# A change to a kernel

A Trainium2 kernel in Tile. Each change is traced through the code before it is run; then its result is given, and at the end why.

## The inputs

From the reference program:

~~~python
kernel_name = 'mk_adj_preln_d2_adj_512_089c84'
def setup_inputs(seed: int = 0):
    np.random.seed(seed)
    _w = jnp.asarray
    def _rec_inputs():
        import jax
        import jax.numpy as jnp
        _gk = jax.random.key(seed)
        x = -0.0005207 + 1.001 * jax.random.normal(jax.random.fold_in(_gk, 1), (4096, 512), jnp.float32)
        _w = (1.0 + jnp.arange(4096, dtype=jnp.float32)) ** -0.5
        _w = _w / _w.mean()
        _pij = jnp.clip(0.00195312 * _w[:, None] * _w[None, :], 0.0, 1.0)
        _a = jax.random.uniform(jax.random.fold_in(_gk, 2), (4096, 4096)) < _pij
        _a = jnp.logical_or(_a, jnp.swapaxes(_a, -1, -2))
        _a = jnp.logical_or(_a, jnp.eye(4096, dtype=bool))
        _af = _a.astype(jnp.float32)
        _af = _af * jax.random.uniform(jax.random.fold_in(_gk, 3), (4096, 4096), jnp.float32, 0.05, 5.41998)
        adj = _af
        return x, adj
    x, adj = _rec_inputs()
    def _L0_gnn_setup():
        import jax, jax.numpy as jnp
        import numpy as np
        N = 4096
        DIM_IN = 512
        DIM_Q = 512
        DIM_K = 512
        N_GRAPHS = 32
        key = jax.random.key(seed)
        ks = jax.random.split(key, 9)
        x = jax.random.normal(ks[0], (N, DIM_IN), dtype=jnp.float32)
        b = jax.random.normal(ks[1], (N, N), dtype=jnp.float32)
        edge_encoding = jax.random.normal(ks[2], (N, N), dtype=jnp.float32)
        ptr = jnp.arange(N_GRAPHS + 1, dtype=jnp.int64) * (N // N_GRAPHS)
        s_in = 1.0 / np.sqrt(DIM_IN)
        Wq = jax.random.normal(ks[3], (DIM_Q, DIM_IN), dtype=jnp.float32) * s_in
        bq = jnp.zeros((DIM_Q,), dtype=jnp.float32)
        Wk = jax.random.normal(ks[4], (DIM_K, DIM_IN), dtype=jnp.float32) * s_in
        bk = jnp.zeros((DIM_K,), dtype=jnp.float32)
        Wv = jax.random.normal(ks[5], (DIM_K, DIM_IN), dtype=jnp.float32) * s_in
        bv = jnp.zeros((DIM_K,), dtype=jnp.float32)
        return {'x': x, 'b': b, 'edge_encoding': edge_encoding, 'ptr': ptr, 'Wq': Wq, 'bq': bq, 'Wk': Wk, 'bk': bk, 'Wv': Wv, 'bv': bv}
    _L0_gnn_all = _L0_gnn_setup()
    _L0_gnn_in = {k: v for k, v in _L0_gnn_all.items() if k in ('ptr', 'Wq', 'bq', 'Wk', 'bk', 'Wv', 'bv', )}
    del _L0_gnn_all
    def _L1_gnn_setup():
        import jax, jax.numpy as jnp
        import numpy as np
        N = 4096
        IN = 512
        H = 8
        D = 64
        EDGE_PROB = 0.01
        key = jax.random.key(seed)
        kx, ka, kw, ko, kd = jax.random.split(key, 5)
        x = jax.random.normal(kx, (N, IN), dtype=jnp.float32)
        adj = (jax.random.uniform(ka, (N, N)) < EDGE_PROB).astype(jnp.float32)
        adj = jnp.maximum(adj, jnp.eye(N, dtype=jnp.float32))
        W = jax.random.normal(kw, (H, IN, D), dtype=jnp.float32) * (1.0 / np.sqrt(IN))
        a_origin = jax.random.normal(ko, (H, D), dtype=jnp.float32) * 0.1
        a_dst = jax.random.normal(kd, (H, D), dtype=jnp.float32) * 0.1
        return {'x': x, 'adj': adj, 'W': W, 'a_origin': a_origin, 'a_dst': a_dst}
    _L1_gnn_all = _L1_gnn_setup()
    _L1_gnn_in = {k: v for k, v in _L1_gnn_all.items() if k in ('W', 'a_origin', 'a_dst', )}
    del _L1_gnn_all
    return {
        "x": x,
        "adj": adj,
        "L0_gnn_ptr": _L0_gnn_in["ptr"],
        "L0_gnn_Wq": _L0_gnn_in["Wq"],
        "L0_gnn_bq": _L0_gnn_in["bq"],
        "L0_gnn_Wk": _L0_gnn_in["Wk"],
        "L0_gnn_bk": _L0_gnn_in["bk"],
        "L0_gnn_Wv": _L0_gnn_in["Wv"],
        "L0_gnn_bv": _L0_gnn_in["bv"],
        "L1_gnn_W": _L1_gnn_in["W"],
        "L1_gnn_a_origin": _L1_gnn_in["a_origin"],
        "L1_gnn_a_dst": _L1_gnn_in["a_dst"],
    }
~~~

## The kernel

This version passes the check below.

~~~python
from contextlib import ExitStack
import concourse.bass as bass
import concourse.tile as tile
from concourse import mybir
from concourse.bass import ds, ts
from concourse.masks import make_identity
from concourse._compat import with_exitstack
F32 = mybir.dt.float32
BF16 = mybir.dt.bfloat16
FP8 = mybir.dt.float8e4
I32 = mybir.dt.int32
AF = mybir.ActivationFunctionType
ALU = mybir.AluOpType
AX = mybir.AxisListType
PSUM = bass.MemoryType.PSUM
DRAM = bass.MemoryType.DRAM
P = 128
N = 4096
D = 512
NT = N // P
KC = D // P
H = 8
HD = D // H
G = 2
HW = D // 2
EW = HW + 6
EN = HW + 5
NEG = -1.0e6
EPS = 1e-5
SCALE = float(D) ** -0.5
BIG_T = 40.0
ACCEPT = 1.5e-18
@with_exitstack
def kernel_body(
    ctx: ExitStack,
    tc: tile.TileContext,
    x: bass.AP,
    adj: bass.AP,
    ptr: bass.AP,
    wqT: bass.AP,
    bq: bass.AP,
    wkT: bass.AP,
    bk: bass.AP,
    wvT: bass.AP,
    bv: bass.AP,
    w1: bass.AP,
    a_dst: bass.AP,
    out: bass.AP,
):
    nc = tc.nc
    NPTR = ptr.shape[1]
    const = ctx.enter_context(tc.tile_pool(name="const", bufs=1))
    dram = ctx.enter_context(tc.tile_pool(name="dram", bufs=1, space=DRAM))
    small = ctx.enter_context(tc.tile_pool(name="small", bufs=3))
    work = ctx.enter_context(tc.tile_pool(name="work", bufs=2))
    at_d = dram.tile([NT, P, NT, P], FP8, name="at_d")
    ident = const.tile([P, P], F32, name="ident")
    make_identity(nc, ident)
    ident_b = const.tile([P, P], BF16, name="ident_b")
    nc.vector.tensor_copy(ident_b, ident)
    neghalf = const.tile([P, 1], F32, name="neghalf")
    nc.gpsimd.memset(neghalf, -0.5)
    bq_sb = const.tile([P, KC], F32, name="bq_sb")
    nc.sync.dma_start(bq_sb, bq)
    bk_sb = const.tile([P, KC], F32, name="bk_sb")
    nc.sync.dma_start(bk_sb, bk)
    bv_sb = const.tile([P, D], F32, name="bv_sb")
    nc.sync.dma_start(bv_sb, bv.to_broadcast([P, D]))
    xs = const.tile([P, NT, D], F32, name="xs")
    def load_x(i0, n):
        nc.sync.dma_start(
            xs[:, i0 : i0 + n, :],
            x[i0 * P : (i0 + n) * P, :].rearrange("(t p) d -> p t d", p=P),
        )
    load_x(0, G)
    gid = const.tile([P, NT], F32, name="gid")
    flag_i = const.tile([1, 1], I32, name="flag_i")
    with tc.tile_pool(name="graphs", bufs=1) as gp:
        ptr_i = gp.tile([P, NPTR], I32, name="ptr_i")
        nc.sync.dma_start(ptr_i, ptr.to_broadcast([P, NPTR]))
        ptr_f = gp.tile([P, NPTR], F32, name="ptr_f")
        nc.vector.tensor_copy(ptr_f, ptr_i)
        pos_i = gp.tile([P, NT], I32, name="pos_i")
        nc.gpsimd.iota(pos_i, pattern=[[P, NT]], base=0, channel_multiplier=1)
        pos = gp.tile([P, NT], F32, name="pos")
        nc.vector.tensor_copy(pos, pos_i)
        cmp = gp.tile([P, NT, NPTR], F32, name="cmp")
        pos_b = pos[:, :, None].to_broadcast([P, NT, NPTR])
        ptr_b = ptr_f[:, None, :].to_broadcast([P, NT, NPTR])
        nc.vector.tensor_tensor(cmp, pos_b, ptr_b, ALU.is_ge)
        nc.vector.tensor_reduce(gid, cmp, AX.X, ALU.add)
        begins = gp.tile([1, NT, NPTR], F32, name="begins")
        nc.vector.tensor_tensor(begins, pos_b[0:1], ptr_b[0:1], ALU.is_equal)
        has = gp.tile([1, NT], F32, name="has")
        nc.vector.tensor_reduce(has, begins, AX.X, ALU.max)
        tiled = gp.tile([1, 1], F32, name="tiled")
        nc.vector.tensor_reduce(tiled, has[:, 1:], AX.X, ALU.min)
        nc.vector.tensor_copy(flag_i, tiled)
    graphs_in_tiles = nc.values_load(flag_i[0:1, 0:1], min_val=0, max_val=1)
    def norm_relu_T(ps_pool, src, dst):
        stats = small.tile([P, 6], F32, name="stats")
        nc.vector.bn_stats(stats, src)
        mv = small.tile([P, 2], F32, name="mv")
        nc.vector.bn_aggr(mv, stats)
        ve = small.tile([P, 1], F32, name="ve")
        nc.gpsimd.tensor_scalar(ve, mv[:, 1:2], EPS, None, ALU.add)
        rstd = small.tile([P, 1], F32, name="rstd")
        nc.gpsimd.tensor_tensor(rstd, ve, neghalf, ALU.pow)
        hn = work.tile([P, D], F32, name="hn")
        nc.vector.tensor_scalar(hn, src, mv[:, 0:1], rstd, ALU.subtract, ALU.mult)
        pt = ps_pool.tile([P, KC, P], F32, name="pt")
        for k in range(KC):
            nc.tensor.transpose(pt[:, k, :], hn[:, ts(k, P)], ident)
        nc.scalar.activation(dst, pt, AF.Relu)
    def mask_T(ps_pool, pool, a, i):
        at8 = pool.tile([P, NT, P], FP8, name="at8")
        for half in range(2):
            a01 = pool.tile([P, N // 2], BF16, name="a01")
            nc.vector.tensor_scalar(a01, a[:, ts(half, N // 2)], 0.0, None, ALU.is_gt)
            for q in range(2):
                pa = ps_pool.tile([P, 8, P], BF16, name="pa")
                for c in range(8):
                    nc.tensor.transpose(pa[:, c, :], a01[:, ts(8 * q + c, P)], ident_b)
                dst = at8[:, ts(2 * half + q, 8), :]
                if q == 0:
                    nc.scalar.activation(dst, pa, AF.Copy, saturate=False)
                else:
                    nc.vector.tensor_copy(dst, pa, saturate=False)
        nc.gpsimd.dma_start(at_d[ds(i, 1)].rearrange("o p t q -> (o p) t q"), at8)
    def scores(pool, ps, same, a, s):
        w = ps.shape[1]
        qk = pool.tile([P, w], F32, name="qk")
        nc.vector.scalar_tensor_tensor(qk, ps, SCALE, same, ALU.mult, ALU.mult)
        nc.vector.scalar_tensor_tensor(qk, a, 2.0, qk, ALU.mult, ALU.add)
        f = pool.tile([P, w], F32, name="f")
        nc.vector.tensor_scalar(f, same, 1.0 - NEG, NEG, ALU.mult, ALU.add)
        nc.vector.tensor_tensor(s, qk, f, ALU.mult)
    def load_weight(pool, src, name):
        t = pool.tile([P, KC, D], F32, name=name)
        nc.sync.dma_start(t, src.rearrange("(k p) m -> p k m", p=P))
        return t
    def projections(sb, ps_t, ps_p, wq, wk, wv, g):
        hT = sb.tile([P, KC, G * P], F32, name="hT")
        for t in range(G):
            norm_relu_T(ps_t, xs[:, G * g + t, :], hT[:, :, ts(t, P)])
        qT = sb.tile([P, KC, G * P], F32, name="qT")
        kT = sb.tile([P, KC, G * P], F32, name="kT")
        for dst, w, b in ((qT, wq, bq_sb), (kT, wk, bk_sb)):
            for m in range(KC):
                pp = ps_p.tile([P, D], F32, name="pp")
                for k in range(KC):
                    nc.tensor.matmul(
                        pp[:, : G * P], w[:, k, ts(m, P)], hT[:, k, :],
                        start=(k == 0), stop=(k == KC - 1),
                    )
                nc.scalar.activation(
                    dst[:, m, :], pp[:, : G * P], AF.Identity, bias=b[:, m : m + 1]
                )
        v = sb.tile([P, G, D], F32, name="v")
        for t in range(G):
            pp = ps_p.tile([P, D], F32, name="pp")
            for k in range(KC):
                nc.tensor.matmul(
                    pp, hT[:, k, ts(t, P)], wv[:, k, :], start=(k == 0), stop=(k == KC - 1)
                )
            nc.vector.tensor_add(v[:, t, :], pp, bv_sb)
        return qT, kT, v
    with tc.If(graphs_in_tiles > 0) as branch:
        with (
            tc.tile_pool(name="w0", bufs=1) as wp,
            tc.tile_pool(name="adj0", bufs=3) as ap,
            tc.tile_pool(name="sb0", bufs=2) as sb,
            tc.tile_pool(name="ps_t0", bufs=2, space=PSUM) as ps_t,
            tc.tile_pool(name="ps_p0", bufs=2, space=PSUM) as ps_p,
            tc.tile_pool(name="ps_a0", bufs=2, space=PSUM) as ps_a,
            tc.tile_pool(name="ps_s0", bufs=2, space=PSUM) as ps_s,
        ):
            wq = load_weight(wp, wqT, "wq")
            wk = load_weight(wp, wkT, "wk")
            wv = load_weight(wp, wvT, "wv")
            for g in range(NT // G):
                if g + 1 < NT // G:
                    load_x(G * (g + 1), G)
                qT, kT, v = projections(sb, ps_t, ps_p, wq, wk, wv, g)
                for t in range(G):
                    i = G * g + t
                    a = ap.tile([P, N], F32, name="a")
                    nc.sync.dma_start(a, adj[ts(i, P), :])
                    mask_T(ps_a, sb, a, i)
                    others = [(0, i * P)] if i else []
                    if i + 1 < NT:
                        others.append(((i + 1) * P, N))
                    pss = ps_s.tile([P, 2, P], F32, name="pss")
                    nc.tensor.matmul(
                        pss[:, 1, :], gid[:, i : i + 1].to_broadcast([P, P]), ident,
                        start=True, stop=True,
                    )
                    for k in range(KC):
                        nc.tensor.matmul(
                            pss[:, 0, :], qT[:, k, ts(t, P)], kT[:, k, ts(t, P)],
                            start=(k == 0), stop=(k == KC - 1),
                        )
                    same = sb.tile([P, P], F32, name="same")
                    nc.vector.tensor_scalar(
                        same, pss[:, 1, :], gid[:, i : i + 1], None, ALU.is_equal
                    )
                    s = sb.tile([P, P], F32, name="s")
                    scores(sb, pss[:, 0, :], same, a[:, ts(i, P)], s)
                    least = small.tile([P, 2], F32, name="least")
                    for n, (c0, c1) in enumerate(others):
                        nc.vector.tensor_reduce(least[:, n : n + 1], a[:, c0:c1], AX.X, ALU.min)
                    nmax = small.tile([P, 1], F32, name="nmax")
                    nc.vector.tensor_reduce(nmax, s, AX.X, ALU.max, negate=True)
                    for n in range(len(others)):
                        nc.vector.scalar_tensor_tensor(
                            nmax, least[:, n : n + 1], -2.0 * NEG, nmax, ALU.mult, ALU.min
                        )
                    sums = small.tile([P, 3], F32, name="sums")
                    for n, (c0, c1) in enumerate(others):
                        nc.scalar.activation(
                            a[:, c0:c1], a[:, c0:c1], AF.Exp, bias=nmax, scale=2.0 * NEG,
                            accum_out=sums[:, n : n + 1],
                        )
                    n = len(others)
                    nc.scalar.activation(s, s, AF.Exp, bias=nmax, accum_out=sums[:, n : n + 1])
                    rsum = small.tile([P, 1], F32, name="rsum")
                    nc.vector.tensor_reduce(rsum, sums[:, : n + 1], AX.X, ALU.add)
                    nc.vector.reciprocal(rsum, rsum)
                    nc.vector.tensor_mul(s, s, same)
                    pt = ps_t.tile([P, KC, P], F32, name="pt")
                    nc.tensor.transpose(pt[:, 0, :], s, ident)
                    sT = sb.tile([P, P], F32, name="sT")
                    nc.scalar.copy(sT, pt[:, 0, :])
                    po = ps_p.tile([P, D], F32, name="pp")
                    nc.tensor.matmul(po, sT, v[:, t, :], start=True, stop=True)
                    nc.vector.scalar_tensor_tensor(
                        xs[:, i, :], po, rsum, xs[:, i, :], ALU.mult, ALU.add
                    )
    with branch.Else():
        qT_d = dram.tile([NT, P, KC, P], F32, name="qT_d")
        kT_d = dram.tile([P, KC, N], F32, name="kT_d")
        v_d = dram.tile([P, NT, D], F32, name="v_d")
        gid_d = dram.tile([NT, P], F32, name="gid_d")
        with (
            tc.tile_pool(name="w0e", bufs=1) as wp,
            tc.tile_pool(name="sb0e", bufs=2) as sb,
            tc.tile_pool(name="ps_t0e", bufs=2, space=PSUM) as ps_t,
            tc.tile_pool(name="ps_p0e", bufs=2, space=PSUM) as ps_p,
        ):
            wq = load_weight(wp, wqT, "wq")
            wk = load_weight(wp, wkT, "wk")
            wv = load_weight(wp, wvT, "wv")
            pg = ps_t.tile([P, KC, P], F32, name="pt")
            nc.tensor.transpose(pg[:NT, 0, :], gid, ident)
            gT = sb.tile([NT, P], F32, name="gT")
            nc.vector.tensor_copy(gT, pg[:NT, 0, :])
            nc.sync.dma_start(gid_d, gT)
            for g in range(NT // G):
                if g + 1 < NT // G:
                    load_x(G * (g + 1), G)
                qT, kT, v = projections(sb, ps_t, ps_p, wq, wk, wv, g)
                for t in range(G):
                    nc.sync.dma_start(qT_d[G * g + t], qT[:, :, ts(t, P)])
                nc.sync.dma_start(kT_d[:, :, ts(g, G * P)], kT)
                nc.sync.dma_start(v_d[:, ts(g, G), :], v)
        CW = 512
        with (
            tc.tile_pool(name="c1", bufs=1) as cp,
            tc.tile_pool(name="sb1", bufs=2) as sb,
            tc.tile_pool(name="ps_t1", bufs=2, space=PSUM) as ps_t,
            tc.tile_pool(name="ps_a1", bufs=2, space=PSUM) as ps_a,
            tc.tile_pool(name="ps_s1", bufs=2, space=PSUM) as ps_s,
            tc.tile_pool(name="ps_o1", bufs=1, space=PSUM) as ps_o,
        ):
            gid_b = cp.tile([P, N], F32, name="gid_b")
            nc.sync.dma_start(
                gid_b, gid_d.rearrange("(o t) p -> o (t p)", o=1).to_broadcast([P, N])
            )
            with tc.For_i(0, NT, 1) as i:
                a = sb.tile([P, N], F32, name="a")
                nc.sync.dma_start(a, adj[ds(i * P, P), :])
                mask_T(ps_a, sb, a, i)
                qT = sb.tile([P, KC, P], F32, name="qT1")
                nc.sync.dma_start(qT, qT_d[ds(i, 1)].rearrange("o p k n -> (o p) k n"))
                mine = small.tile([P, 1], F32, name="mine")
                nc.sync.dma_start(mine, gid_d[ds(i, 1)].rearrange("o (p u) -> (o p) u", u=1))
                same = cp.tile([P, N], BF16, name="same1")
                nc.vector.tensor_scalar(same, gid_b, mine, None, ALU.is_equal)
                for c in range(N // CW):
                    kT = sb.tile([P, KC, CW], F32, name="kT1")
                    nc.sync.dma_start(kT, kT_d[:, :, ts(c, CW)])
                    pss = ps_s.tile([P, CW], F32, name="pss1")
                    for k in range(KC):
                        nc.tensor.matmul(
                            pss, qT[:, k, :], kT[:, k, :], start=(k == 0), stop=(k == KC - 1)
                        )
                    scores(sb, pss, same[:, ts(c, CW)], a[:, ts(c, CW)], a[:, ts(c, CW)])
                nmax = small.tile([P, 1], F32, name="nmax")
                nc.vector.tensor_reduce(nmax, a, AX.X, ALU.max, negate=True)
                rsum = small.tile([P, 1], F32, name="rsum")
                nc.scalar.activation(a, a, AF.Exp, bias=nmax, accum_out=rsum)
                nc.vector.reciprocal(rsum, rsum)
                nc.vector.tensor_mul(a, a, same)
                po = ps_o.tile([P, D], F32, name="po1")
                for c in range(N // CW):
                    v = sb.tile([P, CW // P, D], F32, name="v1")
                    nc.sync.dma_start(v, v_d[:, ts(c, CW // P), :])
                    pt = ps_t.tile([P, KC, P], F32, name="pt")
                    for u in range(CW // P):
                        nc.tensor.transpose(pt[:, u, :], a[:, ds(c * CW + u * P, P)], ident)
                    sT = sb.tile([P, CW // P, P], F32, name="sT1")
                    nc.scalar.copy(sT, pt)
                    for u in range(CW // P):
                        j = c * (CW // P) + u
                        nc.tensor.matmul(
                            po, sT[:, u, :], v[:, u, :], start=(j == 0), stop=(j == NT - 1)
                        )
                row = xs[:, ds(i, 1), :].rearrange("p o d -> p (o d)")
                nc.vector.scalar_tensor_tensor(row, po, rsum, row, ALU.mult, ALU.add)
    pool1 = ctx.enter_context(tc.tile_pool(name="l1", bufs=1))
    w_sb = load_weight(pool1, w1, "w_sb")
    a_sb = pool1.tile([P, D], F32, name="a_sb")
    nc.sync.dma_start(a_sb, a_dst.to_broadcast([P, D]))
    parts = [pool1.tile([P, NT, 2 * EW], BF16, name=f"part{s}") for s in range(3)]
    t_all = pool1.tile([P, NT, H], F32, name="t_all")
    hsum = pool1.tile([P, NT, KC], F32, name="hsum")
    mx_sum = pool1.tile([P, D], F32, name="mx_sum")
    need_i = pool1.tile([1, 1], I32, name="need_i")
    def prepare(sb, ps_t, ps_m, src, dsts, shift, t_out=None, h_out=None):
        hT = sb.tile([P, KC, P], F32, name="hT1")
        norm_relu_T(ps_t, src, hT)
        pm = ps_m.tile([P, D], F32, name="pm")
        for k in range(KC):
            nc.tensor.matmul(pm, hT[:, k, :], w_sb[:, k, :], start=(k == 0), stop=(k == KC - 1))
        ta = sb.tile([P, H, HD], F32, name="ta")
        nc.vector.tensor_mul(ta.rearrange("p h d -> p (h d)"), pm, a_sb)
        t = small.tile([P, H], F32, name="t") if t_out is None else t_out
        nc.vector.tensor_reduce(t, ta, AX.X, ALU.add)
        if h_out is not None:
            nc.vector.tensor_reduce(h_out, hT, AX.X, ALU.add)
        te = small.tile([P, H], F32, name="te")
        if shift is None:
            nc.vector.tensor_scalar(te, t, BIG_T, None, ALU.min)
        else:
            nc.vector.tensor_sub(te, t, shift)
            nc.vector.tensor_scalar(te, te, 0.0, None, ALU.min)
        e = sb.tile([P, 2, EW], F32, name="e")
        nc.gpsimd.memset(e[:, :, EN - 1 :], 1.0)
        nc.scalar.activation(
            e[:, :, HW : HW + 4], te.rearrange("p (g h) -> p g h", g=2), AF.Exp
        )
        nc.vector.tensor_tensor(
            e[:, :, :HW].rearrange("p g (h d) -> p g h d", d=HD),
            pm.rearrange("p (g h d) -> p g h d", g=2, d=HD),
            e[:, :, HW : HW + 4, None].to_broadcast([P, 2, 4, HD]),
            ALU.mult,
        )
        ef = e.rearrange("p g w -> p (g w)")
        nc.scalar.copy(dsts[0], ef)
        rest = sb.tile([P, 2 * EW], F32, name="rest")
        nc.gpsimd.tensor_sub(rest, ef, dsts[0])
        nc.scalar.copy(dsts[1], rest)
        nc.gpsimd.tensor_sub(dsts[2], rest, dsts[1])
    def aggregate(sb, ps_g, i):
        at = sb.tile([P, NT, P], FP8, name="at", bufs=3)
        nc.sync.dma_start(at, at_d[ds(i, 1)].rearrange("o p t q -> (o p) t q"))
        pg = ps_g.tile([P, 2, 512], F32, name="pg")
        for j in range(NT):
            for s in range(3):
                for h in range(2):
                    nc.tensor.matmul(
                        pg[:, h, :EN], at[:, j, :], parts[s][:, j, ds(h * EW, EN)],
                        start=(j == 0 and s == 0), stop=(j == NT - 1 and s == 2),
                    )
        alone = small.tile([P, 1], F32, name="alone")
        nc.vector.tensor_scalar(alone, pg[:, 0, EN - 1 : EN], 0.0, None, ALU.is_equal)
        n_alone = small.tile([P, 1], F32, name="n_alone")
        nc.vector.tensor_scalar(n_alone, alone, float(N), None, ALU.mult)
        den = small.tile([P, H], F32, name="den")
        nc.vector.tensor_scalar(
            den.rearrange("p (g h) -> p g h", g=2), pg[:, :, HW : HW + 4], n_alone, 1e-30,
            ALU.add, ALU.max,
        )
        num = sb.tile([P, D], F32, name="num")
        nc.vector.scalar_tensor_tensor(
            num.rearrange("p (g w) -> p g w", g=2), mx_sum.rearrange("p (g w) -> p g w", g=2),
            alone, pg[:, :, :HW], ALU.mult, ALU.add,
        )
        return num, den
    def scaled(num, r):
        v = num.rearrange("p (h d) -> p h d", d=HD)
        nc.vector.tensor_tensor(v, v, r[:, :, None].to_broadcast([P, H, HD]), ALU.mult)
    ps_t = ctx.enter_context(tc.tile_pool(name="ps_t2", bufs=2, space=PSUM))
    ps_m = ctx.enter_context(tc.tile_pool(name="ps_m2", bufs=2, space=PSUM))
    ps_g = ctx.enter_context(tc.tile_pool(name="ps_g2", bufs=2, space=PSUM))
    with tc.tile_pool(name="sb2", bufs=2) as sb:
        for i in range(NT):
            prepare(
                sb, ps_t, ps_m, xs[:, i, :], [p[:, i, :] for p in parts], None,
                t_out=t_all[:, i, :], h_out=hsum[:, i, :],
            )
    hs = small.tile([P, KC], F32, name="hs")
    nc.vector.tensor_reduce(hs, hsum.rearrange("p t k -> p k t"), AX.X, ALU.add)
    pm = ps_m.tile([P, D], F32, name="pm")
    for k in range(KC):
        nc.tensor.matmul(
            pm, hs[:, k : k + 1].to_broadcast([P, P]), w_sb[:, k, :],
            start=(k == 0), stop=(k == KC - 1),
        )
    nc.scalar.copy(mx_sum, pm)
    with tc.tile_pool(name="sb3", bufs=2) as sb:
        for i in range(NT):
            num, den = aggregate(sb, ps_g, i)
            r = small.tile([P, H], F32, name="r")
            nc.vector.reciprocal(r, den)
            scaled(num, r)
            nc.gpsimd.tensor_add(num, num, xs[:, i, :])
            nc.scalar.dma_start(out[ts(i, P), :], num)
    tm = small.tile([P, 1], F32, name="tm")
    nc.vector.tensor_reduce(
        tm, t_all.rearrange("p t h -> p (t h)"), AX.X, ALU.max, apply_absolute_value=True
    )
    pt = ps_t.tile([P, KC, P], F32, name="pt")
    nc.tensor.transpose(pt[:1, 0, :], tm, ident)
    need = small.tile([1, 1], F32, name="need")
    nc.vector.tensor_reduce(need, pt[:1, 0, :], AX.X, ALU.max)
    nc.vector.tensor_scalar(need, need, BIG_T, None, ALU.is_gt)
    nc.vector.tensor_copy(need_i, need)
    far = nc.values_load(need_i[0:1, 0:1], min_val=0, max_val=1)
    with tc.If(far > 0):
        done = pool1.tile([P, NT, H], F32, name="done")
        nc.vector.memset(done, 0.0)
        shift = pool1.tile([P, H], F32, name="shift")
        levels_i = pool1.tile([1, 1], I32, name="levels_i")
        mm = small.tile([P, 2, H], F32, name="mm")
        t_hn = t_all.rearrange("p t h -> p h t")
        nc.vector.tensor_reduce(mm[:, 0, :], t_hn, AX.X, ALU.max)
        nc.vector.tensor_reduce(mm[:, 1, :], t_hn, AX.X, ALU.min, negate=True)
        pt = ps_t.tile([P, KC, P], F32, name="pt")
        nc.tensor.transpose(pt[: 2 * H, 0, :], mm.rearrange("p a h -> p (a h)"), ident)
        mcol = small.tile([2 * H, 1], F32, name="mcol")
        nc.vector.tensor_reduce(mcol, pt[: 2 * H, 0, :], AX.X, ALU.max)
        pb = ps_t.tile([P, KC, P], F32, name="pt")
        nc.tensor.matmul(
            pb[:, 0, : 2 * H], mcol.to_broadcast([2 * H, P]), ident[: 2 * H, : 2 * H],
            start=True, stop=True,
        )
        nc.vector.tensor_copy(shift, pb[:, 0, :H])
        span = small.tile([P, H], F32, name="span")
        nc.vector.tensor_tensor(span, shift, pb[:, 0, H : 2 * H], ALU.add)
        levels = small.tile([P, 1], F32, name="levels")
        nc.vector.tensor_reduce(levels, span, AX.X, ALU.max)
        nc.vector.tensor_scalar(levels, levels, 1.0 / BIG_T, 1.0, ALU.mult, ALU.add)
        nc.vector.tensor_scalar(levels, levels, 1.0e9, None, ALU.min)
        nc.vector.tensor_copy(levels_i, levels[0:1])
        n_levels = nc.values_load(levels_i[0:1, 0:1], min_val=1, max_val=1 << 30)
        nc.sync.dma_start(out.rearrange("(t p) d -> p t d", p=P), xs)
        with tc.For_i(0, n_levels, 1):
            with tc.tile_pool(name="sb4", bufs=2) as sb, tc.For_i(0, NT, 1) as i:
                prepare(
                    sb, ps_t, ps_m, xs[:, ds(i, 1), :].rearrange("p o d -> p (o d)"),
                    [p[:, ds(i, 1), :].rearrange("p o w -> p (o w)") for p in parts], shift,
                )
            with tc.tile_pool(name="sb5", bufs=2) as sb, tc.For_i(0, NT, 1) as i:
                sofar = sb.tile([P, D], F32, name="sofar")
                nc.sync.dma_start(sofar, out[ds(i * P, P), :])
                num, den = aggregate(sb, ps_g, i)
                row = done[:, ds(i, 1), :].rearrange("p o h -> p (o h)")
                take = small.tile([P, H], F32, name="take")
                nc.vector.tensor_scalar(take, den, ACCEPT, None, ALU.is_ge)
                nc.vector.tensor_tensor(take, take, row, ALU.is_gt)
                nc.vector.tensor_add(row, row, take)
                r = small.tile([P, H], F32, name="r")
                nc.vector.reciprocal(r, den)
                nc.vector.tensor_mul(r, r, take)
                scaled(num, r)
                nc.vector.tensor_add(num, num, sofar)
                nc.sync.dma_start(out[ds(i * P, P), :], num)
            nc.vector.tensor_scalar(shift, shift, BIG_T, None, ALU.subtract)
def kernel(
    x, adj, L0_gnn_ptr, L0_gnn_Wq, L0_gnn_bq, L0_gnn_Wk, L0_gnn_bk, L0_gnn_Wv, L0_gnn_bv,
    L1_gnn_W, L1_gnn_a_origin, L1_gnn_a_dst,
):
    import numpy as np
    import concourse.bacc as bacc
    from concourse.bass_utils import run_bass_kernel_spmd
    nc = bacc.Bacc("TRN2", target_bir_lowering=False, num_devices=1)
    ins = {
        "x": x,
        "adj": adj,
        "ptr": np.reshape(L0_gnn_ptr, (1, -1)),
        "wqT": np.transpose(L0_gnn_Wq),
        "bq": np.transpose(np.reshape(L0_gnn_bq, (KC, P))),
        "wkT": np.transpose(L0_gnn_Wk),
        "bk": np.transpose(np.reshape(L0_gnn_bk, (KC, P))),
        "wvT": np.transpose(L0_gnn_Wv),
        "bv": np.reshape(L0_gnn_bv, (1, D)),
        "w1": np.reshape(np.transpose(L1_gnn_W, (1, 0, 2)), (D, D)),
        "a_dst": np.reshape(L1_gnn_a_dst, (1, D)),
    }
    arrays, args = {}, []
    for name, v in ins.items():
        v = np.ascontiguousarray(v)
        arrays[name] = v
        args.append(
            nc.dram_tensor(name, v.shape, mybir.dt.from_np(v.dtype), kind="ExternalInput").ap()
        )
    args.append(nc.dram_tensor("out", (N, D), F32, kind="ExternalOutput").ap())
    with tile.TileContext(nc) as tc:
        kernel_body(tc, *args)
    r = run_bass_kernel_spmd(nc, [arrays], core_ids=[0])
    return r.results[0]["out"]
~~~

## The check

Each version is built for the chip and then run in the instruction-level simulator with its race detector on. The run must end, and the outputs must be finite and agree with the reference within bounds. A version can fail by a data race, a semaphore race, a deadlock, NaN or inf, wrong values, a read of memory that it has not written, or a refusal by the build. The simulator fills memory that was never written with NaN and refuses most reads of bytes that still belong to an earlier tile. Tile gives a tile its slot at its first write; tiles of one tag take their slots in the order in which the code first writes them, while other ready work may be reordered; a deadlock over slots is found when the kernel is built.

## Change 1, to the kernel above

~~~diff
--- before.py
+++ after.py
@@ -19,6 +19,8 @@
 D = 512
 NT = N // P
 KC = D // P
+BY = 4
+NW = NT // BY
 H = 8
 HD = D // H
 G = 2
@@ -53,7 +55,7 @@
     dram = ctx.enter_context(tc.tile_pool(name="dram", bufs=1, space=DRAM))
     small = ctx.enter_context(tc.tile_pool(name="small", bufs=3))
     work = ctx.enter_context(tc.tile_pool(name="work", bufs=2))
-    at_d = dram.tile([NT, P, NT, P], FP8, name="at_d")
+    at_d = dram.tile([NT, P, NW, P, BY], FP8, name="at_d")
     ident = const.tile([P, P], F32, name="ident")
     make_identity(nc, ident)
     ident_b = const.tile([P, P], BF16, name="ident_b")
@@ -113,20 +115,26 @@
             nc.tensor.transpose(pt[:, k, :], hn[:, ts(k, P)], ident)
         nc.scalar.activation(dst, pt, AF.Relu)
     def mask_T(ps_pool, pool, a, i):
-        at8 = pool.tile([P, NT, P], FP8, name="at8")
+        a8 = pool.tile([P, N], FP8, name="a8")
+        nc.vector.tensor_scalar(
+            a8.rearrange("p (c w b) -> p c b w", c=NW, b=BY),
+            a.rearrange("p (c b w) -> p c b w", c=NW, b=BY),
+            0.0, 1.0, ALU.is_gt, ALU.add, saturate=False,
+        )
+        words = a8.bitcast(F32)
+        at8 = pool.tile([P, N], FP8, name="at8")
         for half in range(2):
-            a01 = pool.tile([P, N // 2], BF16, name="a01")
-            nc.vector.tensor_scalar(a01, a[:, ts(half, N // 2)], 0.0, None, ALU.is_gt)
-            for q in range(2):
-                pa = ps_pool.tile([P, 8, P], BF16, name="pa")
-                for c in range(8):
-                    nc.tensor.transpose(pa[:, c, :], a01[:, ts(8 * q + c, P)], ident_b)
-                dst = at8[:, ts(2 * half + q, 8), :]
-                if q == 0:
-                    nc.scalar.activation(dst, pa, AF.Copy, saturate=False)
-                else:
-                    nc.vector.tensor_copy(dst, pa, saturate=False)
-        nc.gpsimd.dma_start(at_d[ds(i, 1)].rearrange("o p t q -> (o p) t q"), at8)
+            pa = ps_pool.tile([P, NW // 2, P], F32, name="pa")
+            for c in range(NW // 2):
+                nc.tensor.transpose(pa[:, c, :], words[:, ts(half * NW // 2 + c, P)], ident)
+            dst = at8.bitcast(F32)[:, ts(half, N // BY // 2)].rearrange("p (c w) -> p c w", w=P)
+            if half == 0:
+                nc.scalar.copy(dst, pa)
+            else:
+                nc.vector.tensor_copy(dst, pa)
+        nc.gpsimd.dma_start(
+            at_d[ds(i, 1)].rearrange("o p c q b -> (o p) (c q b)"), at8
+        )
     def scores(pool, ps, same, a, s):
         w = ps.shape[1]
         qk = pool.tile([P, w], F32, name="qk")
@@ -362,8 +370,13 @@
         nc.scalar.copy(dsts[1], rest)
         nc.gpsimd.tensor_sub(dsts[2], rest, dsts[1])
     def aggregate(sb, ps_g, i):
-        at = sb.tile([P, NT, P], FP8, name="at", bufs=3)
-        nc.sync.dma_start(at, at_d[ds(i, 1)].rearrange("o p t q -> (o p) t q"))
+        at8 = sb.tile([P, NW, P, BY], FP8, name="at8")
+        nc.sync.dma_start(at8, at_d[ds(i, 1)].rearrange("o p c q b -> (o p) c q b"))
+        at = sb.tile([P, NT, P], FP8, name="at")
+        nc.vector.tensor_scalar(
+            at.rearrange("p (c b) q -> p c b q", b=BY), at8.rearrange("p c q b -> p c b q"),
+            -1.0, None, ALU.add, saturate=False,
+        )
         pg = ps_g.tile([P, 2, 512], F32, name="pg")
         for j in range(NT):
             for s in range(3):
@@ -461,7 +474,7 @@
                     sb, ps_t, ps_m, xs[:, ds(i, 1), :].rearrange("p o d -> p (o d)"),
                     [p[:, ds(i, 1), :].rearrange("p o w -> p (o w)") for p in parts], shift,
                 )
-            with tc.tile_pool(name="sb5", bufs=2) as sb, tc.For_i(0, NT, 1) as i:
+            with tc.tile_pool(name="sb5", bufs=1) as sb, tc.For_i(0, NT, 1) as i:
                 sofar = sb.tile([P, D], F32, name="sofar")
                 nc.sync.dma_start(sofar, out[ds(i * P, P), :])
                 num, den = aggregate(sb, ps_g, i)
~~~

### Trace

1. The diff, hunk by hunk.
 - Constants: `BY = 4`, `NW = 8`.
 - `at_d`: shape `[NT, P, NT, P]` becomes `[NT, P, NW, P, BY]`, in FP8. Bytes per (i, p) stay 8·128·4 = 4096.
 - `mask_T`: tag `a01` goes and `a8` (4096 B) arrives. `at8` becomes 2-D. `pa` becomes `[P, 4, P]` F32, one per half. There are four word transposes per half, copies in F32, and a flattened store.
 - `aggregate`: new tag `at8`, `at` loses `bufs=3`, and a vector op is added between load and matmul.
 - `sb5`: `bufs` goes from 2 to 1.

2. The packing write. The output view is `"p (c w b) -> p c b w"` with c=8, b=4, so w=128; byte address is 512c + 4w + b. The input view `"p (c b w) -> p c b w"` reads column 512c + 128b + w.
 - First: byte 0 holds column 0, byte 1 holds column 128, byte 4 holds column 1.
 - Middle: c=3, w=5, b=2 puts column 1797 at byte 1558.
 - Last: byte 4095 holds column 3584+384+127 = 4095.
 - All 4096 bytes are written once, so `words` reads no unwritten byte. Three free dims plus the partition dim fit the 4-D operand form.

3. Can the words contain patterns that do not survive an fp32 path? `ALU.is_gt, ALU.add` with 0.0 and 1.0 gives 1.0 or 2.0. In e4 these are bytes 0x38 and 0x40. Each fp32 word has top byte 0x38 or 0x40, so it is a positive normal number of about 4e-5 or 2 to 3. No zero, subnormal, infinity or NaN can be formed, and the added 1.0 closes that danger.

4. Are the low bytes kept by the PE? `words[:, ts(half * NW // 2 + c, P)]` parses as `(half*8)//2 + c`, giving 0..3 and then 4..7. Both operands are F32 (`ident`), as is `pa`. The Trainium skill's PSUM page says a transpose writes the input dtype uncast. Seen as arithmetic, each output is one word times 1.0 plus finite zeros, which is exact in fp32. No bf16 identity is mixed in. `ident_b` is now merely unread.

5. PSUM. `pa` is 4·128·4 = 2048 B, one bank, the same as the former 8·128·2. The PSUM pool sums do not move. Four transposes fill disjoint 512-byte columns; clearing accumulate bits is harmless because nothing accumulates. ACT reads half 0's tile and DVE reads half 1's, so the engines share no bank. Writes after reads across the two slots are tracked by tile. Tiles per call drop from four to two.

6. Evacuation. `at8.bitcast(F32)` is 1024 words; `ts(half, N // BY // 2)` is 0..511, then 512..1023, viewed as 4×128, matching `pa`. Output and input are both F32, so ACT's copy and DVE's copy pass normal values unchanged. After both halves all 4096 bytes are written before the store reads `at8`. Partition w, word 128c + p, byte b now holds the mark for row 128i + p, column 512c + 128b + w.

7. Store and reload. The store flattens `(c q b)` with strides 512, 4, 1, contiguous 4096 B per partition, so it matches `[P, N]`. The reload names dims p, c, q, b; both sides are in the same contiguous order, so it carries the same bytes. Does a 4-byte innermost dim threaten the descriptor limit? Even unmerged it is 128·8·128 = 131072 runs, or 8192 per engine over 16, below 65,535. The register-indexed `ds(i, 1)` in the Else branch addresses the same shape.

8. Unpacking. `at` is viewed as `"p (c b) q -> p c b q"`, the source as `"p c q b -> p c b q"`. For j = 4c + b, `at[w, j, q]` becomes the mark for row q of tile i, column 128j + w. j=0 gives columns 0..127; j=13 (c=3, b=1) starts at 1536+128 = 1664 = 13·128; j=31 starts at 3968. Adding -1.0 returns exactly 0.0 or 1.0, both exact in FP8. The matmul therefore gets its former operand. The whole of `at` is written before `at[:, j, :]` is read, and Tile supplies the DMA→DVE→PE waits.

9. Legality of the new vector ops. FP8 tensors lie in SBUF and a 1-byte dtype may start anywhere; the F32 bitcasts start on word boundaries. Neither op accumulates. Whether `tensor_scalar` takes `saturate` the way `tensor_copy` and `activation` do is not visible in the printed lines; it remains a small build risk.

10. Space in layer 0. `a01` was 2048·2 = 4096 B, and `a8` is 4096 B, with the same buffer count. `at8` is unchanged. Both branches keep their totals.

11. Space in layer 1, in bytes.
 - `const`: 512+256+32+32+32+2048+65536+128+32 = 68608. `small`: 23 tags, one of them 64 B, give 24·32·3 = 2304. `work`: 4096. Together 75008.
 - `l1`: 8192 + 2048 + 3·33536 + 1024 + 512 + 2048 + 32 + 1024 + 32 + 32 = 115552. Running total 190560.
 - `sb3` now: `at8` 8192 + `at` 8192 + `num` 4096 = 20480, reaching 211040. The limit of about 208 KiB is about 212992, leaving 1952.
 - Former `sb5`: 3·4096 + `sofar` 4096 + `num` 4096 = 20480, the same peak over the same base, and that kernel builds.
 - New `sb5` with one buffer: 4096+4096+2048+2048 = 12288. With two buffers it would be 24576 and overflow, so the cut to one is what keeps this loop inside.

12. Does one buffer in `sb5` create a slot cycle? The body is traced once and each of `sofar`, `at8`, `at`, `num` is allocated once in it. `sofar` is last read by the add into `num`, `at8` by the unpack, `at` by the matmuls, and `num` by the store. None needs a second slot to free its first, and the back edge is a full barrier. In `sb3` with two slots, `at8` of trip 2 waits for the unpack of trip 0 and `at` of trip 2 for the matmuls of trip 0; both depend only on earlier work. No cycle arises.

13. Ordering in `mask_T`: the packing op reads `a` before the in-place `Exp` (If branch) or `scores` (Else branch) overwrites it; Tile's access history orders that write after the read, as it must also do for `a8` read through the `words` view.

14. Weighing. The riskiest access is the bytes-as-fp32 transpose. The line `0.0, 1.0, ALU.is_gt, ALU.add` keeps every word normal, and the unpack view restores order and value. Residual risk lies in builder acceptance of the FP8 vector forms and the narrow `sb3` margin, which an earlier equal peak covers. The forecast is that the version passes.

Verdict before the run: it passes the check (chance of passing: 83 in 100).

### Result

The version passed the check. It also gave the right result on a Trainium2 chip.

## Why change 1 passed

A near version was refused by the build:

~~~text
ValueError: Not enough space for pool "sb3" with 24 kb per partition, max_allocated=0 in MemoryType.SB. There was 21.75 kb per partition left
  Pool allocated at kernel.py:424
  line 523, in kernel: kernel_body(tc, *args)
~~~

From that version to this one:

~~~diff
--- before.py
+++ after.py
@@ -371,5 +371,5 @@
         nc.gpsimd.tensor_sub(dsts[2], rest, dsts[1])
     def aggregate(sb, ps_g, i):
-        at8 = sb.tile([P, NW, P, BY], FP8, name="at8", bufs=3)
+        at8 = sb.tile([P, NW, P, BY], FP8, name="at8")
         nc.sync.dma_start(at8, at_d[ds(i, 1)].rearrange("o p c q b -> (o p) c q b"))
         at = sb.tile([P, NT, P], FP8, name="at")
@@ -475,5 +475,5 @@
                     [p[:, ds(i, 1), :].rearrange("p o w -> p (o w)") for p in parts], shift,
                 )
-            with tc.tile_pool(name="sb5", bufs=2) as sb, tc.For_i(0, NT, 1) as i:
+            with tc.tile_pool(name="sb5", bufs=1) as sb, tc.For_i(0, NT, 1) as i:
                 sofar = sb.tile([P, D], F32, name="sofar")
                 nc.sync.dma_start(sofar, out[ds(i * P, P), :])
~~~

The first risk is value. FP8 marks travel as F32 words through the transposes and copies. `0.0, 1.0, ALU.is_gt, ALU.add` makes each byte 0x38 or 0x40, so every word is a normal number. The Trainium skill's PSUM page says transposes write the input dtype uncast. The unpack view restores column order, and `-1.0` restores 0 or 1.

The second risk is space. The rule, from the message, is that a pool must fit what is left: 21.75 KiB, or 22272 B, at `sb3`. With `name="at8", bufs=3`, `sb3` needs 3·4096 + 2·4096 + 2·2048 = 24576 B, exactly the message's 24 kb. Dropping `bufs=3` gives 20480 B, which fits.

In the kernel before the change `sb3` held 3·4096 + 2·2048 = 16384 B, and `sb5` held 20480 B with `sofar`.

The message does not reach `sb5`. By count, the near version's `sb5` would need 28672 B, and two buffers without `bufs=3` would need 24576 B; both are over (not run). `bufs=1` makes it 12288 B.

The trace in hindsight. Steps 3, 4 and 8 decided the values; step 11 decided the space. One number in step 11 is false: "leaving 1952". The message leaves 22272 B before `sb3`, so 20480 B leaves 1792 B. The trace's base of 190560 B recounts from the printed tiles; the 160 B between the two are not accounted for by printed lines, and the fit stands. Its `sb5` counts of 12288 and 24576 B also recount.

Step 9 left open whether `tensor_scalar` takes `saturate` and the FP8 forms; the passing build settles that. The chip run settles that the packed words survive the transposes there.

To carry over. When a change adds a staging tile to a nearly full pool, multiply each tag's bytes by its own `bufs` in every pool that calls the helper. When bytes are packed into fp32 words, check that every possible word is a normal number.
